# Attention PSUM bank plan: Wo·prob product moved to the value-projection banks, with the PE and ACT waits and order around it

A Trainium2 kernel in raw Bass, reviewed for correctness before it was run.

## The reference

~~~python
import numpy as np
import jax
import jax.numpy as jnp
def _softmax(x, axis=-1):
    return jax.nn.softmax(x, axis=axis)
def _gelu(x):
    return jax.nn.gelu(x, approximate=True)
def _silu(x):
    return jax.nn.silu(x)
def _sigmoid(x):
    return jax.nn.sigmoid(x)
def _layernorm(x, axis=-1, eps=1e-05):
    m = jnp.mean(x, axis=axis, keepdims=True)
    v = jnp.var(x, axis=axis, keepdims=True)
    return (x - m) / jnp.sqrt(v + eps)
def _scatter_add(tgt, idx, src, axis=0):
    return tgt.at[idx].add(src)
def _segment_sum(src, seg, n):
    return jax.ops.segment_sum(src, seg, n)
kernel_name = 'mk_xattn_ffn_d1_seqx_r4_b0bbc6'
def setup_inputs(seed: int=0):
    np.random.seed(seed)
    _w = jnp.asarray
    def _rec_inputs():
        import jax
        import jax.numpy as jnp
        _rk = jax.random.key(seed)
        x = -0.000125 + 0.9999 * jax.random.normal(jax.random.fold_in(_rk, 1), (16, 128, 1024), jnp.float32)
        _lenS = 128 - jax.random.randint(jax.random.fold_in(_rk, 7), (16,), 0, max(1, 128 // 4) + 1, jnp.int32)
        _lenS2 = 128 - jax.random.randint(jax.random.fold_in(_rk, 8), (16,), 0, max(1, 128 // 4) + 1, jnp.int32)
        _ctx_4096P = jax.random.normal(jax.random.fold_in(_rk, 11), (16, 16, 1024), jnp.float32)
        _ctx_4096c = jax.random.dirichlet(jax.random.fold_in(_rk, 511), 0.3 * jnp.ones((16,), jnp.float32), (16, 128))
        _ctx_4096t = jnp.einsum('bsk,bkd->bsd', _ctx_4096c, _ctx_4096P)
        _ctx_4096t = _ctx_4096t * jax.lax.rsqrt(jnp.mean(jnp.square(_ctx_4096t)) + 1e-12) * 0.953939
        ctx_4096 = -1.52775e-05 + 0.999936 * (_ctx_4096t + 0.3 * jax.random.normal(jax.random.fold_in(_rk, 611), (16, 128, 1024), jnp.float32))
        return (x, ctx_4096)
    x, ctx_4096 = _rec_inputs()
    def _L0_xattn_setup():
        import jax, jax.numpy as jnp
        import numpy as np
        NUM_HEADS = 8
        def _proj(W, b, x):
            return jnp.einsum('oi,bil->bol', W, x) + b[:, None]
        key = jax.random.key(seed)
        ks = jax.random.split(key, 11)
        B, D, L = (16, 128, 1024)
        s = 1.0 / np.sqrt(D).astype(np.float32)
        return {'x_query': jax.random.normal(ks[0], (B, D, L), jnp.float32), 'x_key': jax.random.normal(ks[1], (B, D, L), jnp.float32), 'x_value': jax.random.normal(ks[2], (B, D, L), jnp.float32), 'Wq': jax.random.normal(ks[3], (D, D), jnp.float32) * s, 'bq': jax.random.normal(ks[4], (D,), jnp.float32) * 0.01, 'Wk': jax.random.normal(ks[5], (D, D), jnp.float32) * s, 'bk': jax.random.normal(ks[6], (D,), jnp.float32) * 0.01, 'Wv': jax.random.normal(ks[7], (D, D), jnp.float32) * s, 'bv': jax.random.normal(ks[8], (D,), jnp.float32) * 0.01, 'Wo': jax.random.normal(ks[9], (D, D), jnp.float32) * s, 'bo': jax.random.normal(ks[10], (D,), jnp.float32) * 0.01}
    _L0_xattn_all = _L0_xattn_setup()
    _L0_xattn_in = {k: v for k, v in _L0_xattn_all.items() if k in ('Wq', 'bq', 'Wk', 'bk', 'Wv', 'bv', 'Wo', 'bo')}
    del _L0_xattn_all
    def _L0_ffn_setup():
        import jax, jax.numpy as jnp
        import numpy as np
        GROUP = 64
        def dequant_q40(w, s, out_features, in_features):
            msb = w >> 4
            lsb = (w & 15 ^ 8) - 8
            g = jnp.concatenate([msb, lsb], axis=1).reshape(-1, GROUP)
            deq = g.astype(s.dtype) * s[:, None]
            return deq.reshape(out_features, in_features)
        key = jax.random.key(seed)
        ks = jax.random.split(key, 7)
        dim, hidden = (1024, 2752)
        B, S = (2, 512)
        def packed(k, din, dout):
            return jax.random.randint(k, (din * dout // GROUP // 2, GROUP), -128, 128, dtype=jnp.int32)
        def scales(k, din, dout):
            return (jax.random.uniform(k, (din * dout // GROUP,), dtype=jnp.float32) + 0.5) * 0.01
        x = jax.random.normal(ks[0], (B, S, dim), dtype=jnp.float32)
        w1 = packed(ks[1], dim, hidden)
        s1 = scales(ks[2], dim, hidden)
        w2 = packed(ks[3], hidden, dim)
        s2 = scales(ks[4], hidden, dim)
        w3 = packed(ks[5], dim, hidden)
        s3 = scales(ks[6], dim, hidden)
        return {'x': x, 'w1': w1, 's1': s1, 'w2': w2, 's2': s2, 'w3': w3, 's3': s3}
    _L0_ffn_all = _L0_ffn_setup()
    _L0_ffn_in = {k: v for k, v in _L0_ffn_all.items() if k in ('w1', 's1', 'w2', 's2', 'w3', 's3')}
    del _L0_ffn_all
    return {'x': x, 'ctx_4096': ctx_4096, 'L0_xattn_Wq': _L0_xattn_in['Wq'], 'L0_xattn_bq': _L0_xattn_in['bq'], 'L0_xattn_Wk': _L0_xattn_in['Wk'], 'L0_xattn_bk': _L0_xattn_in['bk'], 'L0_xattn_Wv': _L0_xattn_in['Wv'], 'L0_xattn_bv': _L0_xattn_in['bv'], 'L0_xattn_Wo': _L0_xattn_in['Wo'], 'L0_xattn_bo': _L0_xattn_in['bo'], 'L0_ffn_w1': _L0_ffn_in['w1'], 'L0_ffn_s1': _L0_ffn_in['s1'], 'L0_ffn_w2': _L0_ffn_in['w2'], 'L0_ffn_s2': _L0_ffn_in['s2'], 'L0_ffn_w3': _L0_ffn_in['w3'], 'L0_ffn_s3': _L0_ffn_in['s3']}
def reference(x, ctx_4096, L0_xattn_Wq, L0_xattn_bq, L0_xattn_Wk, L0_xattn_bk, L0_xattn_Wv, L0_xattn_bv, L0_xattn_Wo, L0_xattn_bo, L0_ffn_w1, L0_ffn_s1, L0_ffn_w2, L0_ffn_s2, L0_ffn_w3, L0_ffn_s3):
    import jax
    import jax.numpy as jnp
    def _L0_xattn_ref(x_query, x_key, x_value, Wq, bq, Wk, bk, Wv, bv, Wo, bo):
        import jax, jax.numpy as jnp
        import numpy as np
        NUM_HEADS = 8
        def _proj(W, b, x):
            return jnp.einsum('oi,bil->bol', W, x) + b[:, None]
        B, D, L = x_query.shape
        h = NUM_HEADS
        Lh = L // h
        q = _proj(Wq, bq, x_query)
        k = _proj(Wk, bk, x_key)
        v = _proj(Wv, bv, x_value)
        qh = q.reshape(B, D, h, Lh).transpose(2, 0, 1, 3)
        kh = k.reshape(B, D, h, Lh).transpose(2, 0, 1, 3)
        vh = v.reshape(B, D, h, Lh).transpose(2, 0, 1, 3)
        scale = 1.0 / jnp.sqrt(jnp.asarray(Lh, x_query.dtype))
        scores = jnp.einsum('hbdk,hbek->hbde', qh, kh) * scale
        p = jax.nn.softmax(scores, axis=-1)
        xh = jnp.einsum('hbde,hbek->hbdk', p, vh)
        x = xh.transpose(1, 2, 0, 3).reshape(B, D, L)
        return _proj(Wo, bo, x)
    def _L0_ffn_ref(x, w1, s1, w2, s2, w3, s3):
        import jax, jax.numpy as jnp
        import numpy as np
        GROUP = 64
        def dequant_q40(w, s, out_features, in_features):
            msb = w >> 4
            lsb = (w & 15 ^ 8) - 8
            g = jnp.concatenate([msb, lsb], axis=1).reshape(-1, GROUP)
            deq = g.astype(s.dtype) * s[:, None]
            return deq.reshape(out_features, in_features)
        dim = x.shape[-1]
        hidden = w1.shape[0] * w1.shape[1] * 2 // dim
        W1 = dequant_q40(w1, s1, hidden, dim)
        W3 = dequant_q40(w3, s3, hidden, dim)
        W2 = dequant_q40(w2, s2, dim, hidden)
        a = jnp.einsum('bsd,hd->bsh', x, W1)
        b = jnp.einsum('bsd,hd->bsh', x, W3)
        h = jax.nn.silu(a) * b
        return jnp.einsum('bsh,dh->bsd', h, W2)
    x = x + _L0_xattn_ref(_layernorm(x, axis=-1), ctx_4096, ctx_4096, L0_xattn_Wq, L0_xattn_bq, L0_xattn_Wk, L0_xattn_bk, L0_xattn_Wv, L0_xattn_bv, L0_xattn_Wo, L0_xattn_bo)
    x = x + _L0_ffn_ref(_layernorm(x, axis=-1), L0_ffn_w1, L0_ffn_s1, L0_ffn_w2, L0_ffn_s2, L0_ffn_w3, L0_ffn_s3)
    return x
_drawn_inputs = setup_inputs
def setup_inputs(seed=0):
    import zlib
    import numpy as np
    out = dict(_drawn_inputs(seed))
    spreads = {}
    factors = {'L0_xattn_bq': 8.0, 'L0_xattn_bk': 8.0, 'L0_xattn_bv': 36.294, 'L0_xattn_bo': 8.0}
    for name, (base, spread) in spreads.items():
        noise = np.random.default_rng([zlib.crc32(name.encode()), seed]).standard_normal(out[name].shape)
        drawn = base * np.exp(spread * noise) if base else spread * noise
        out[name] = jnp.asarray(drawn.astype(out[name].dtype))
    for name, factor in factors.items():
        out[name] = (out[name] * factor).astype(out[name].dtype)
    return out
~~~

## The kernel before

This version passed the check below.

Parts that the change does not touch are left out, as marked.

~~~python
import concourse.bass as bass
from concourse import mybir
from contextlib import ExitStack
def kernel_body(nc, x, ctx_in, wq, bq, wk, bk, wv, bv, wo, bo, w1, s1, w2, s2, w3, s3, out):
    fp32, fp16, i32 = mybir.dt.float32, mybir.dt.float16, mybir.dt.int32
    ALU, ACT, AX = mybir.AluOpType, mybir.ActivationFunctionType, mybir.AxisListType
    B, D, L = x.shape
    P = 128
    H = 8
    LH = L // H
    HH = H // 2
    HL = HH * LH
    G = 64
    F = w1.shape[0] * 2 * G // L
    NT = -(-F // P)
    LAST = F - (NT - 1) * P
    K = L // P
    T = B * D
    TW = 512
    TS = T // TW
    TOK = TW // P
    YG = TOK * L // 512
    GT = TS * YG
    ROWG = F // G
    MB = L // (2 * P)
    EPS = 1e-5
    SCALE = float(LH) ** -0.5
    XS = 10
    WS = 11
    HSH = 13
    TINY = 2.0 ** -40
    LAG = YG + 1
    WARM = 48
    with ExitStack() as stack:
        def sb(name, shape, dt):
            return stack.enter_context(nc.sbuf_tensor(name, shape, dt))
        def sem(name):
            return stack.enter_context(nc.semaphore(name))
# ... lines 39 to 42 left out
        raw = sb("raw", [P, 2, 12 * G], i32)
        q_int = sb("q_int", [P, 2, L], i32)
        w_nat16 = sb("w_nat16", [P, 2, 2, L], fp16)
        s1_sb = sb("s1_sb", [P, NT - 1, 2 * K], fp32)
        s3_sb = sb("s3_sb", [P, NT - 1, 2 * K], fp32)
        s31_sb = sb("s31_sb", [P, 2 * K], fp32)
        s2_sb = sb("s2_sb", [P, 2 * MB, ROWG + 1], fp32)
        ident = sb("ident", [P, P], fp32)
        ident16 = sb("ident16", [P, P], fp16)
        wT = sb("wT", [P, 4, P], fp32)
        bq_row = sb("bq_row", [P, P], fp32)
        bk_row = sb("bk_row", [P, P], fp32)
        bv_col = sb("bv_col", [P, 1], fp32)
        bo_col = sb("bo_col", [P, 1], fp32)
        neg_half = sb("neg_half", [P, 1], fp32)
        smax = sb("smax", [P, 3], fp32)
        smax31 = sb("smax31", [P, 1], fp32)
        smax_all = sb("smax_all", [P, 3], fp32)
        pow2 = sb("pow2", [P, 3], fp32)
        winv = sb("winv", [P, 3], fp32)
        prod = sb("prod", [P, 1], fp32)
        a_scale = sb("a_scale", [P, 1], fp32)
        h_scale = sb("h_scale", [P, 1], fp32)
        y_scale = sb("y_scale", [P, 1], fp32)
        stats1 = sb("stats1", [P, 2, 6], fp32)
        stats2 = sb("stats2", [P, 2, 6], fp32)
        mv1 = sb("mv1", [P, 2], fp32)
        mv2 = sb("mv2", [P, 2], fp32)
        ln1 = sb("ln1", [P, 2], fp32)
        ln2 = sb("ln2", [P, 2], fp32)
        rstd1 = sb("rstd1", [P, 1], fp32)
        rstd2 = sb("rstd2", [P, 1], fp32)
        nb1 = sb("nb1", [P, 1], fp32)
        nb2 = sb("nb2", [P, 1], fp32)
        gate_dve = sb("gate_dve", [P, 1], fp32)
        gate_pool = sb("gate_pool", [P, 1], fp32)
        nmax = sb("nmax", [P, H], fp32)
        rsum = sb("rsum", [P, H], fp32)
        rinv = sb("rinv", [P, H], fp32)
        def part(n, count, dt=fp32):
            view = shared[:, n * L:(n + count) * L]
            return view if dt is fp32 else view.bitcast(dt)
        ctx = [part(0, 1), part(1, 1)]
        vbuf = [part(2, 1), part(3, 1)]
        xn, qT, kT, prob, wop, x2 = (part(n, 1) for n in range(4, 10))
        x2_16 = xT[:, B - 1].rearrange("p h k s -> p (h k s)")
        turned = xT[:, B - 2].rearrange("p h k s -> p (h k s)")
        x2_16_last = part(1, 1, fp16)
        w_nat = part(9, 1)
        h_hi = [part(0, 1, fp16), part(1, 1, fp16)]
        h_lo = [part(2, 1, fp16), part(3, 1, fp16)]
        silu_sb = [part(4, 1)[:, 0:TW], part(4, 1)[:, TW:2 * TW]]
        h32 = [part(5, 1)[:, 0:TW], part(5, 1)[:, TW:2 * TW]]
        w13 = [w13_even[:, :], part(6, 2, fp16)]
        w2T = [part(8, 1, fp16), part(9, 1, fp16)]
        def w13_at(slot, which, half):
            o = (2 * which + half) * L
            return w13[slot][:, o:o + L]
        def w2_at(slot, half, odd):
            return w2T[slot][:, half * L:(half + 1) * L].rearrange("p (m r c) -> p r m c", m=MB, r=2)[:, odd]
        bank = [stack.enter_context(nc.psum_tensor(f"bank{n}", [P, 512], fp32)) for n in range(8)]
        q_ps, k_ps, v_ps, s_ps = bank[0:2], bank[2:4], bank[4:6], bank[6:8]
        wop_ps, y_ps = bank[0:2], bank[2:4]
        a_ps, b_ps, o_ps, end_ps = [bank[0], bank[2]], [bank[1], bank[3]], bank[4:6], bank[6:8]
        s_scales = sem("s_scales")
        s_proj_in = sem("s_proj_in")
        s_bias_in = sem("s_bias_in")
        s_ident = sem("s_ident")
        s_projT = sem("s_projT")
        s_proj = sem("s_proj")
        s_bias = sem("s_bias")
        s_smax = sem("s_smax")
        s_smax31 = sem("s_smax31")
        s_smax_all = sem("s_smax_all")
        s_pow = sem("s_pow")
        s_sc = sem("s_sc")
        x_in = [sem("x_in0"), sem("x_in1")]
        c_in = [sem("c_in0"), sem("c_in1")]
        s_bn1, s_mv1, s_ln1, s_rstd1, s_xn = (sem(n) for n in ("s_bn1", "s_mv1", "s_ln1", "s_rstd1", "s_xn"))
        s_bn2, s_mv2, s_ln2, s_rstd2, s_x2 = (sem(n) for n in ("s_bn2", "s_mv2", "s_ln2", "s_rstd2", "s_x2"))
        s_nb1, s_nb2 = sem("s_nb1"), sem("s_nb2")
        s_q, s_k, s_v = sem("s_q"), sem("s_k"), sem("s_v")
        s_qe, s_ke, s_ve = sem("s_qe"), sem("s_ke"), sem("s_ve")
        s_score = sem("s_score")
        s_nmax = sem("s_nmax")
        s_exp = sem("s_exp")
        s_rinv = sem("s_rinv")
        s_prob = sem("s_prob")
        s_wop = sem("s_wop")
        s_wope = sem("s_wope")
        s_att = sem("s_att")
        s_res = sem("s_res")
        s_xhi, s_xlo = sem("s_xhi"), sem("s_xlo")
        s_turned = sem("s_turned")
        s_xT = sem("s_xT")
        raw_in = [sem("raw_in0"), sem("raw_in1")]
        s_unp = sem("s_unp")
        s_wf, s_whi, s_wlo = sem("s_wf"), sem("s_whi"), sem("s_wlo")
        s_turn = sem("s_turn")
        w_in = [sem("w1_in"), sem("w3_in"), sem("w2_in")]
        s_ab = sem("s_ab")
        s_silu, s_h, s_hhi, s_hlo = sem("s_silu"), sem("s_h"), sem("s_hhi"), sem("s_hlo")
        s_y = sem("s_y")
        s_acc = sem("s_acc")
        s_y_end = sem("s_y_end")
        s_acc_end = sem("s_acc_end")
        s_out = sem("s_out")
        def after(eng, s, count):
            if not (type(count) is int and count <= 0):
                eng.wait_ge(s, count)
        def num(at):
            return 2 * at[0] + at[1]
        def nxt(at):
            return (at[0], 1) if at[1] == 0 else (at[0] + 1, 0)
        def prv(at):
            return (at[0], 0) if at[1] == 1 else (at[0] - 1, 1)
        END = ((NT - 1) // 2, 1)
        def ups(n):
            return min(GT, n * 4 // 3)
        def ends(n):
            return max(0, (n - LAG) * 4 // 3)
        def is_end(at):
            return type(at[0]) is int and at == END
        def mat(at, m):
            if is_end(at) and m == 2:
# ... lines 168 to 236 left out
        def _(pool):
# ... lines 238 to 256 left out
            def scale_prob(at):
                b = num(at)
                for hf in range(2):
                    pool.wait_ge(s_rinv, 2 * b + hf + 1)
                    p = prob[:, hf * HL:(hf + 1) * HL].rearrange("p (h e) -> p h e", h=HH)
                    r = rinv[:, hf * HH:(hf + 1) * HH].unsqueeze(2).to_broadcast([P, HH, LH])
                    nc.gpsimd.tensor_tensor(p, p, r, ALU.mult).then_inc(s_prob, 1)
            def x_low(at, last=False):
# ... lines 265 to 268 left out
                nc.gpsimd.tensor_tensor(dst, x2, hi, ALU.subtract).then_inc(s_xlo, 1)
            def att_step(at, first=False, ahead=True):
                if not first:
                    rstd_2(prv(at))
                scale_prob(at)
                if ahead:
                    rstd_1(nxt(nxt(at)))
                if not first:
                    x_low(prv(at))
            def normalise_scales():
# ... lines 279 to 288 left out
            def split(at, m):
                n, slot, _ = mat(at, m)
                f = q_int[:, slot, :].bitcast(fp32)
                pool.wait_ge(s_wf, n + 1)
                before, tile = ((m + 1) % 3, num(at) + m // 2) if not is_end(at) or m < 2 else (2, num(at))
                after(pool, w_in[before], 16 * tile)
                gate()
# ... lines 296 to 300 left out
                o = t * TW
                pool.wait_ge(s_hhi, n + 1)
                nc.gpsimd.tensor_tensor(h_lo[at[1]][:, o:o + TW], h32[t % 2], h_hi[at[1]][:, o:o + TW],
                                        ALU.subtract).then_inc(s_hlo, 1)
            def ffn_step(at):
                for t in range(TS):
                    if t < 3 and not (t == 1 and is_end(nxt(at))):
                        split(nxt(at), t)
                    h_low(at, t)
            rstd_1((0, 0))
            rstd_1((0, 1))
            att_step((0, 0), first=True)
            att_step((0, 1))
            pool.wait_ge(s_smax, 5)
            nc.gpsimd.partition_all_reduce(smax_all[:, :], smax[:, :], P, bass.bass_isa.ReduceOp.max).then_inc(s_smax_all, 1)
            att_step((1, 0))
            normalise_scales()
            att_step((1, 1))
            att_step((2, 0))
            split((0, 0), 0)
            att_step((2, 1))
            split((0, 0), 1)
            with pool.Fori(3, B // 2 - 1) as u:
                att_step((u, 0))
                att_step((u, 1))
            last = B // 2 - 1
            att_step((last, 0), ahead=False)
            att_step((last, 1), ahead=False)
            rstd_2((last, 1))
            h_low((0, 0), 0)
            x_low((last, 1), last=True)
            split((0, 0), 2)
            h_low((0, 0), 1)
            split((0, 1), 0)
            h_low((0, 0), 2)
            split((0, 1), 1)
            h_low((0, 0), 3)
            split((0, 1), 2)
            ffn_step((0, 1))
            with pool.Fori(1, NT // 2 - 1) as u:
                ffn_step((u, 0))
                ffn_step((u, 1))
            ffn_step((NT // 2 - 1, 0))
        @block.scalar
        def _(act):
            def copy_v(at):
                b = num(at)
                for hf in range(2):
                    act.wait_ge(s_v, 2 * b + hf + 1)
                    after(act, s_att, 2 * (b - 1))
                    nc.scalar.activation(vbuf[at[1]][:, hf * HL:(hf + 1) * HL], v_ps[hf][:, :], ACT.Identity,
                                         bias=bv_col[:, 0:1]).then_inc(s_ve, 1)
            def exps(at):
                b = num(at)
                for h in range(H):
                    hf, o = h // HH, (h % HH) * LH
                    if h % HH == 0:
                        act.wait_ge(s_nmax, 2 * b + hf + 1)
                        after(act, s_wop, 2 * b)
                        after(act, s_rinv, 2 * b)
                    nc.scalar.activation(prob[:, h * LH:(h + 1) * LH], s_ps[hf][:, o:o + LH], ACT.Exp,
                                         bias=nmax[:, h:h + 1], accum_out=rsum[:, h:h + 1]).then_inc(s_exp, 1)
            def copy_wop(at, ps=wop_ps):
                b = num(at)
                for hf in range(2):
                    act.wait_ge(s_wop, 2 * b + hf + 1)
                    after(act, s_att, 2 * b)
                    nc.scalar.activation(wop[:, hf * HL:(hf + 1) * HL], ps[hf][:, :], ACT.Copy).then_inc(s_wope, 1)
            def x_high(at, last=False):
                b = num(at)
                act.wait_ge(s_x2, b + 1)
                after(act, s_turned, 16 * b)
                dst = (x2_16_last if last else x2_16)[:, 0:L]
                nc.scalar.activation(dst, x2, ACT.Copy).then_inc(s_xhi, 1)
            def turn_x(at, dst=turned, src=x2_16):
                b = num(at)
                act.wait_ge(s_xlo, b + 1)
                after(act, s_xT, 16 * min(b, B - 2) if type(b) is int else 16 * b)
                nc.scalar.sem_inc(s_turn, 1)
                act.dma_start(dst.rearrange("p (c s) -> p c s", s=D), src, transpose=True).then_inc(s_turned, 16)
            def place_xT(at):
                b = num(at)
                act.wait_ge(s_turned, 16 * (b + 1))
                act.dma_start(xT[:, bass.ds(b, 1)].rearrange("p b h k s -> p (b h k s)"), turned).then_inc(s_xT, 16)
            def norm(b, s_nb, nb, r, dst, s_free, used, s_done):
                after(act, s_free, used)
                act.wait_ge(s_nb, b + 1)
                nc.scalar.activation(dst, acc[:, bass.ds(b, 1), :].rearrange("p a l -> p (a l)"), ACT.Identity,
                                     bias=nb[:, 0:1], scale=r[:, 0:1]).then_inc(s_done, 1)
            def norm_1(at):
                norm(num(at), s_nb1, nb1, rstd1, xn, s_q, 2 * num(at), s_xn)
            def norm_2(at):
                norm(num(at), s_nb2, nb2, rstd2, x2, s_xlo, num(at), s_x2)
            def att_step(at, first=False, last=False, ahead=True, placed=True):
                exps(at)
                if not first:
                    norm_2(prv(at))
                if placed:
                    place_xT(prv(prv(at)))
                if not last:
                    copy_v(nxt(at))
                if not first:
                    x_high(prv(at))
                copy_wop(at)
                if ahead:
                    norm_1(nxt(nxt(at)))
                if not first:
                    turn_x(prv(at))
            def weight_slot(at, m):
                n, slot, _ = mat(at, m)
                i = num(at)
                if m < 2:
                    after(act, s_ab, TS * (i - 1))
                    dst = w13[at[1]][:, 2 * m * L:2 * (m + 1) * L]
                else:
                    after(act, s_y, GT * (i - 1))
                    dst = w2T[at[1]]
                act.wait_ge(s_wlo, n + 1)
                nc.scalar.sem_inc(s_turn, 1)
                act.dma_start(dst.rearrange("p (c r) -> p c r", r=P), w_nat16[:, slot, :, :].rearrange("p h l -> p (h l)"),
                              transpose=True).then_inc(w_in[m], 16)
            def silu(at, t):
                n = TS * num(at) + t
                act.wait_ge(s_ab, n + 1)
                after(act, s_h, n - 1)
                if is_end(at):
                    nc.scalar.activation(silu_sb[t % 2][0:LAST], a_ps[t % 2][LAST:P, :], ACT.Silu,
                                         scale=a_scale[LAST:P, 0:1]).then_inc(s_silu, 1)
                else:
                    nc.scalar.activation(silu_sb[t % 2], a_ps[t % 2][:, :], ACT.Silu, scale=a_scale[:, 0:1]).then_inc(s_silu, 1)
            def h_high(at, t):
                rows = slice(0, LAST if is_end(at) else P)
                act.wait_ge(s_h, TS * num(at) + t + 1)
                after(act, s_y, GT * (num(at) - 1))
                nc.scalar.activation(h_hi[at[1]][rows, t * TW:(t + 1) * TW], h32[t % 2][rows], ACT.Copy).then_inc(s_hhi, 1)
            def ffn_step(at):
                for t in range(TS):
                    silu(at, t)
                    if t == 0:
                        weight_slot(at, 2)
                    elif t < 3 and not is_end(at) and not (t == 2 and is_end(nxt(at))):
                        weight_slot(nxt(at), t - 1)
                    h_high(at, t)
            for n, w in enumerate((wk, wv, wq, wo)):
                act.dma_start(w_nat[:, n * P:(n + 1) * P], w).then_inc(s_proj_in, 16)
            act.wait_ge(s_projT, 4)
            for n in range(4):
                nc.scalar.activation(wT[:, n, :], bank[6][:, n * P:(n + 1) * P], ACT.Copy).then_inc(s_proj, 1)
            act.wait_ge(s_bias_in, 16 * 4)
            norm_1((0, 0))
            copy_v((0, 0))
            norm_1((0, 1))
            att_step((0, 0), first=True, placed=False)
            att_step((0, 1), placed=False)
            with act.Fori(1, B // 2 - 1) as u:
                att_step((u, 0))
                att_step((u, 1))
            last = B // 2 - 1
            weight_slot((0, 0), 0)
            weight_slot((0, 0), 1)
            att_step((last, 0), ahead=False)
            exps((last, 1))
            norm_2((last, 0))
            place_xT((last - 1, 1))
            copy_wop((last, 1), ps=bank[2:4])
            x_high((last, 0))
            turn_x((last, 0))
            act.wait_ge(s_pow, 8)
            silu((0, 0), 0)
            h_high((0, 0), 0)
            norm_2((last, 1))
            silu((0, 0), 1)
            x_high((last, 1), last=True)
            h_high((0, 0), 1)
            turn_x((last, 1), dst=x2_16, src=x2_16_last)
            act.wait_ge(s_att, 2 * B)
            weight_slot((0, 0), 2)
            silu((0, 0), 2)
            weight_slot((0, 1), 0)
            h_high((0, 0), 2)
            weight_slot((0, 1), 1)
            silu((0, 0), 3)
            h_high((0, 0), 3)
            ffn_step((0, 1))
            with act.Fori(1, NT // 2 - 1) as u:
                ffn_step((u, 0))
                ffn_step((u, 1))
            ffn_step((NT // 2 - 1, 0))
            ffn_step(END)
        @block.tensor
        def _(pe):
            def cols(n, w=P):
                return slice(n * w, (n + 1) * w)
            def project(at):
                b = num(at)
                pe.wait_ge(c_in[at[1]], 16 * (at[0] + 1))
                for hf in range(2):
                    after(pe, s_res, 2 * (b - 2) + hf + 1)
                    for h in range(HH):
                        mm = nc.tensor.matmul(k_ps[hf][:, cols(h)], ctx[at[1]][:, cols(hf * HH + h)], wT[:, 0, :], start=True, stop=True)
                    mm.then_inc(s_k, 1)
                for hf in range(2):
                    after(pe, s_ve, 2 * (b - 1) + hf + 1)
                    nc.tensor.matmul(v_ps[hf][:, :], wT[:, 1, :], ctx[at[1]][:, cols(hf, HL)], start=True, stop=True).then_inc(s_v, 1)
                pe.wait_ge(s_xn, b + 1)
                for hf in range(2):
                    after(pe, s_wope, 2 * (b - 2) + hf + 1)
                    for h in range(HH):
                        mm = nc.tensor.matmul(q_ps[hf][:, cols(h)], xn[:, cols(hf * HH + h)], wT[:, 2, :], start=True, stop=True)
                    mm.then_inc(s_q, 1)
            def scores(at):
                b = num(at)
                for hf in range(2):
                    pe.wait_ge(s_qe, 2 * b + hf + 1)
                    pe.wait_ge(s_ke, 2 * b + hf + 1)
                    after(pe, s_exp, H * (b - 1) + HH * (hf + 1))
                    for h in range(HH):
                        c = cols(hf * HH + h)
                        mm = nc.tensor.matmul(s_ps[hf][:, cols(h)], qT[:, c], kT[:, c], start=True, stop=True)
                    mm.then_inc(s_score, 1)
            def wo_prob(at, last, ps=wop_ps):
                b = num(at)
                for hf in range(2):
                    pe.wait_ge(s_prob, 2 * b + hf + 1)
                    if not last:
                        pe.wait_ge(s_qe, 2 * (b + 1) + hf + 1)
                    for h in range(HH):
                        mm = nc.tensor.matmul(ps[hf][:, cols(h)], prob[:, cols(hf * HH + h)], wT[:, 3, :], start=True, stop=True)
                    mm.then_inc(s_wop, 1)
            def attend(at, last, ps=y_ps):
                b = num(at)
                for hf in range(2):
                    pe.wait_ge(s_wope, 2 * b + hf + 1)
                    pe.wait_ge(s_ve, 2 * b + hf + 1)
                    if not last:
                        pe.wait_ge(s_ke, 2 * (b + 1) + hf + 1)
                    for h in range(HH):
                        c = cols(hf * HH + h)
                        mm = nc.tensor.matmul(ps[hf][:, cols(h)], wop[:, c], vbuf[at[1]][:, c], start=True, stop=True)
                    mm.then_inc(s_att, 1)
            def att_step(at, first=False):
                scores(at)
                project(nxt(at))
                wo_prob(at, last=False)
                attend(at, last=False)
            def product(dst, w_hi, w_lo, t, k):
                dst = dst[:, :].rearrange("p (b s) -> p b s", s=D)
                x_hi, x_lo = (xT[:, t * TOK:(t + 1) * TOK, half, k, :] for half in range(2))
                nc.tensor.matmul(dst, w_hi, x_hi, start=(k == 0), stop=False)
                nc.tensor.matmul(dst, w_hi, x_lo, start=False, stop=False)
                return nc.tensor.matmul(dst, w_lo, x_hi, start=False, stop=(k == K - 1))
            def gate_up(at, t, piece):
                n = TS * num(at) + t
                m, part_of = piece // 4, piece % 4
                dst = (a_ps, b_ps)[m][t % 2]
                if t == 0 and part_of == 0:
                    pe.wait_ge(w_in[m], 16 * (num(at) + 1))
                if piece == 0:
                    after(pe, s_h, n - 1)
                for k in range(2 * part_of, 2 * part_of + 2):
                    mm = product(dst, w13_at(at[1], m, 0)[:, cols(k)], w13_at(at[1], m, 1)[:, cols(k)], t, k)
                if piece == 7:
                    mm.then_inc(s_ab, 1)
            def down(at, t, g):
                n = GT * num(at) + YG * t + g
                if t == 0 and g == 0:
                    pe.wait_ge(w_in[2], 16 * (num(at) + 1))
                if g == 0:
                    pe.wait_ge(s_hlo, TS * num(at) + t + 1)
                after(pe, s_acc, n if t == g == 0 else n - 1)
                tok, odd = cols(t * TOK + g // 2), g % 2
                dst = o_ps[g % 2][:, :].rearrange("p (m c) -> p m c", m=MB)
                hi, lo = h_hi[at[1]], h_lo[at[1]]
                nc.tensor.matmul(dst, hi[:, tok], w2_at(at[1], 0, odd), start=True, stop=False)
                nc.tensor.matmul(dst, hi[:, tok], w2_at(at[1], 1, odd), start=False, stop=False)
                nc.tensor.matmul(dst, lo[:, tok], w2_at(at[1], 0, odd), start=False, stop=True).then_inc(s_y, 1)
            def gate_up_end(t, k):
                if t == 0 and k == 0:
                    pe.wait_ge(w_in[0], 16 * NT)
                if k == 0:
                    pe.wait_ge(s_h, TS * (NT - 1) + t - 1)
                mm = product(a_ps[t % 2], w13_at(1, 0, 0)[:, cols(k)], w13_at(1, 0, 1)[:, cols(k)], t, k)
                if k == K - 1:
                    mm.then_inc(s_ab, 1)
            def down_end(n):
                if n == 0:
                    pe.wait_ge(w_in[2], 16 * NT)
                if n % YG == 0:
                    pe.wait_ge(s_hlo, TS * (NT - 1) + n // YG + 1)
                after(pe, s_acc_end, n - 1)
                tok, odd = cols(n // 2), n % 2
                dst = end_ps[n % 2][:, :].rearrange("p (m c) -> p m c", m=MB)
                nc.tensor.matmul(dst, h_hi[1][:, tok], w2_at(1, 0, odd), start=True, stop=False)
                nc.tensor.matmul(dst, h_hi[1][0:LAST, tok], w2_at(1, 1, odd)[0:LAST], start=False, stop=True).then_inc(s_y_end, 1)
            def ffn_step(at):
                for t in range(TS):
                    for piece in range(8):
                        gate_up(at, t, piece)
                        down(prv(at), t, piece)
            def gate_up_all(at, t):
                pe.wait_ge(s_xT, 16 * min(TOK * (t + 1), B - 2))
                if t == TS - 1:
                    pe.wait_ge(s_turned, 16 * B)
                for piece in range(8):
                    gate_up(at, t, piece)
            pe.wait_ge(s_ident, 4)
            for n in range(WARM):
                nc.tensor.matmul(bank[7][:, cols(n % 4)], ident16[:, :], ident16[:, :], start=True, stop=True)
            pe.wait_ge(s_proj_in, 16 * 4)
            for n in range(4):
                nc.tensor.transpose(bank[6][:, cols(n)], w_nat[:, cols(n)], ident[:, :]).then_inc(s_projT, 1)
            pe.wait_ge(s_proj, 4)
            project((0, 0))
            att_step((0, 0), first=True)
            att_step((0, 1))
            with pe.Fori(1, B // 2 - 1) as u:
                att_step((u, 0))
                att_step((u, 1))
            last = B // 2 - 1
            att_step((last, 0))
            scores((last, 1))
            pe.wait_ge(s_wope, 2 * (B - 1))
            gate_up_all((0, 0), 0)
            pe.wait_ge(s_res, 2 * (B - 1))
            wo_prob((last, 1), last=True, ps=bank[2:4])
            attend((last, 1), last=True, ps=bank[6:8])
            gate_up_all((0, 0), 1)
            gate_up_all((0, 0), 2)
            gate_up_all((0, 0), 3)
            ffn_step((0, 1))
            with pe.Fori(1, NT // 2 - 1) as u:
                ffn_step((u, 0))
                ffn_step((u, 1))
            ffn_step((NT // 2 - 1, 0))
            for n in range(GT + 1):
                for piece in range(ups(n), ups(n + 1)):
                    gate_up_end(piece // YG, piece % YG)
                if n < GT:
                    down(prv(END), n // YG, n % YG)
                for group in range(ends(n), ends(n + 1)):
                    down_end(group)
        @block.vector
        def _(dve):
            def gate():
                nc.vector.memset(gate_dve[:, :], 0.0)
            def stats(b, src, st, mv, ln, s_bn, s_mv, s_ln, scale):
                gate()
                for hf in range(2):
                    nc.vector.bn_stats(st[:, hf, :], src[:, hf * 512:(hf + 1) * 512]).then_inc(s_bn, 1)
                dve.wait_ge(s_bn, 2 * (b + 1))
                gate()
                nc.vector.bn_aggr(mv[:, :], st[:, :, :]).then_inc(s_mv, 1)
                dve.wait_ge(s_mv, b + 1)
                nc.vector.tensor_scalar(ln[:, 0:1], mv[:, 0:1], -1.0, None, ALU.mult).then_inc(s_ln, 1)
                nc.vector.tensor_scalar(ln[:, 1:2], mv[:, 1:2], EPS, scale, ALU.add, ALU.mult).then_inc(s_ln, 1)
            def x_row(b):
                return acc[:, bass.ds(b, 1), :].rearrange("p a l -> p (a l)")
            def stats_1(at):
                b = num(at)
                dve.wait_ge(x_in[at[1]], 16 * (at[0] + 1))
                after(dve, s_nb1, b)
                stats(b, x_row(b), stats1, mv1, ln1, s_bn1, s_mv1, s_ln1, 1.0)
            def stats_2(at):
                b = num(at)
                dve.wait_ge(s_res, 2 * (b + 1))
                after(dve, s_nb2, b)
                stats(b, x_row(b), stats2, mv2, ln2, s_bn2, s_mv2, s_ln2, 2.0 ** (-2 * XS))
            def copy_q(at, hf):
                b = num(at)
                dve.wait_ge(s_q, 2 * b + hf + 1)
                bias = bq_row[:, :].unsqueeze(1).to_broadcast([P, HH, P])
                nc.vector.scalar_tensor_tensor(out=qT[:, hf * HL:(hf + 1) * HL].rearrange("p (h o) -> p h o", h=HH),
                                               in0=q_ps[hf][:, :].rearrange("p (h o) -> p h o", h=HH), scalar=SCALE,
                                               in1=bias, op0=ALU.mult, op1=ALU.add).then_inc(s_qe, 1)
            def copy_k(at, hf):
                b = num(at)
                dve.wait_ge(s_k, 2 * b + hf + 1)
                bias = bk_row[:, :].unsqueeze(1).to_broadcast([P, HH, P])
                nc.vector.tensor_tensor(kT[:, hf * HL:(hf + 1) * HL].rearrange("p (h o) -> p h o", h=HH),
                                        k_ps[hf][:, :].rearrange("p (h o) -> p h o", h=HH), bias, ALU.add).then_inc(s_ke, 1)
            def maxes(at):
                b = num(at)
                for hf in range(2):
                    dve.wait_ge(s_score, 2 * b + hf + 1)
                    after(dve, s_exp, H * b)
                    nc.vector.tensor_reduce(nmax[:, hf * HH:(hf + 1) * HH], s_ps[hf][:, :].rearrange("p (h e) -> p h e", h=HH),
                                            AX.X, ALU.max, negate=True).then_inc(s_nmax, 1)
            def invert(at, hf):
                b = num(at)
                dve.wait_ge(s_exp, H * b + HH * (hf + 1))
                after(dve, s_prob, 2 * b)
                nc.vector.reciprocal(rinv[:, hf * HH:(hf + 1) * HH], rsum[:, hf * HH:(hf + 1) * HH]).then_inc(s_rinv, 1)
            def residual(at, ps=y_ps):
                b = num(at)
                for hf in range(2):
                    dve.wait_ge(s_att, 2 * b + hf + 1)
                    after(dve, s_xn, b + 1)
                    xs = x_row(b)[:, hf * HL:(hf + 1) * HL]
                    nc.vector.scalar_tensor_tensor(out=xs, in0=ps[hf][:, :], scalar=bo_col[:, 0:1], in1=xs,
                                                   op0=ALU.add, op1=ALU.add).then_inc(s_res, 1)
            def att_step(at, first=False, ahead=True, between=None):
                maxes(at)
                if not first:
                    stats_2(prv(at))
                for hf in range(2):
                    invert(at, hf)
                    copy_k(nxt(at), hf)
                if ahead:
                    stats_1(nxt(nxt(at)))
                for hf in range(2):
                    copy_q(nxt(at), hf)
                if between:
                    between()
# ... lines 714 to 782 left out
            def ffn_step(at):
                for t in range(TS):
                    if t < 3 and not (t == 1 and is_end(nxt(at))):
                        weights(nxt(at), t)
                    for g in range(YG):
                        add_y(prv(at), t, g)
                    make_h(at, t)
            def largest_scales():
                dve.wait_ge(s_scales, 16 * (4 + MB))
                for n, s_sb in enumerate((s1_sb[:, :, :], s3_sb[:, :, :])):
                    nc.vector.tensor_reduce(smax[:, n:n + 1], s_sb, AX.XY, ALU.max, apply_absolute_value=True).then_inc(s_smax, 1)
            def largest_scales_2():
                nc.vector.tensor_reduce(smax[:, 2:3], s2_sb[:, :, 0:ROWG], AX.XY, ALU.max, apply_absolute_value=True).then_inc(s_smax, 1)
                nc.vector.tensor_reduce(smax31[:, :], s31_sb[:, :], AX.X, ALU.max, apply_absolute_value=True).then_inc(s_smax31, 1)
                dve.wait_ge(s_smax31, 1)
                dve.wait_ge(s_smax, 3)
# ... lines 799 to 825 left out
            for hf in range(2):
                copy_q((0, 0), hf)
            att_step((0, 0), first=True, between=largest_scales)
            att_step((0, 1), between=largest_scales_2)
            att_step((1, 0), between=powers)
# ... lines 831 to 842 left out
            weights((0, 0), 2)
            residual((last, 1), ps=bank[6:8])
            stats_2((last, 1))
            make_h((0, 0), 0)
# ... lines 847 to 866 left out
_INS = ['x', 'ctx_4096', 'L0_xattn_Wq', 'L0_xattn_bq', 'L0_xattn_Wk', 'L0_xattn_bk', 'L0_xattn_Wv', 'L0_xattn_bv',
        'L0_xattn_Wo', 'L0_xattn_bo', 'L0_ffn_w1', 'L0_ffn_s1', 'L0_ffn_w2', 'L0_ffn_s2', 'L0_ffn_w3', 'L0_ffn_s3']
def kernel(**inputs):
# ... lines 870 to 875 left out
    for name in _INS:
        a = _np.ascontiguousarray(inputs[name])
        arrays[f"in_{name}_dram"] = a
        args.append(nc.dram_tensor(f"in_{name}_dram", a.shape, _mybir.dt.from_np(a.dtype), kind="ExternalInput").ap())
    shape = inputs['x'].shape
    args.append(nc.dram_tensor("out_0_dram", shape, _mybir.dt.float32, kind="ExternalOutput").ap())
# ... lines 882 to 885 left out
~~~

## The change

The Wo·prob product leaves the query banks and shares banks 4 and 5 with the value projection, so the query projection of the next batch no longer has a wait of its own for a Wo·prob copy. The value copy moves up in the ACT step, because Wo·prob now needs the value banks emptied. In the tail, the last Wo·prob uses its ordinary banks, and it and the last attend run right after the first gate/up tile. The wait on the previous residual moves down to the point where banks 2 and 3 are taken again.

~~~diff
--- before.py
+++ after.py
@@ -101,9 +101,9 @@
         def w2_at(slot, half, odd):
             return w2T[slot][:, half * L:(half + 1) * L].rearrange("p (m r c) -> p r m c", m=MB, r=2)[:, odd]
         bank = [stack.enter_context(nc.psum_tensor(f"bank{n}", [P, 512], fp32)) for n in range(8)]
         q_ps, k_ps, v_ps, s_ps = bank[0:2], bank[2:4], bank[4:6], bank[6:8]
-        wop_ps, y_ps = bank[0:2], bank[2:4]
+        wop_ps, y_ps = bank[4:6], bank[2:4]
         a_ps, b_ps, o_ps, end_ps = [bank[0], bank[2]], [bank[1], bank[3]], bank[4:6], bank[6:8]
         s_scales = sem("s_scales")
         s_proj_in = sem("s_proj_in")
         s_bias_in = sem("s_bias_in")
@@ -359,14 +359,14 @@
                         after(act, s_wop, 2 * b)
                         after(act, s_rinv, 2 * b)
                     nc.scalar.activation(prob[:, h * LH:(h + 1) * LH], s_ps[hf][:, o:o + LH], ACT.Exp,
                                          bias=nmax[:, h:h + 1], accum_out=rsum[:, h:h + 1]).then_inc(s_exp, 1)
-            def copy_wop(at, ps=wop_ps):
+            def copy_wop(at):
                 b = num(at)
                 for hf in range(2):
                     act.wait_ge(s_wop, 2 * b + hf + 1)
                     after(act, s_att, 2 * b)
-                    nc.scalar.activation(wop[:, hf * HL:(hf + 1) * HL], ps[hf][:, :], ACT.Copy).then_inc(s_wope, 1)
+                    nc.scalar.activation(wop[:, hf * HL:(hf + 1) * HL], wop_ps[hf][:, :], ACT.Copy).then_inc(s_wope, 1)
             def x_high(at, last=False):
                 b = num(at)
                 act.wait_ge(s_x2, b + 1)
                 after(act, s_turned, 16 * b)
@@ -392,14 +392,14 @@
             def norm_2(at):
                 norm(num(at), s_nb2, nb2, rstd2, x2, s_xlo, num(at), s_x2)
             def att_step(at, first=False, last=False, ahead=True, placed=True):
                 exps(at)
+                if not last:
+                    copy_v(nxt(at))
                 if not first:
                     norm_2(prv(at))
                 if placed:
                     place_xT(prv(prv(at)))
-                if not last:
-                    copy_v(nxt(at))
                 if not first:
                     x_high(prv(at))
                 copy_wop(at)
                 if ahead:
@@ -461,9 +461,9 @@
             att_step((last, 0), ahead=False)
             exps((last, 1))
             norm_2((last, 0))
             place_xT((last - 1, 1))
-            copy_wop((last, 1), ps=bank[2:4])
+            copy_wop((last, 1))
             x_high((last, 0))
             turn_x((last, 0))
             act.wait_ge(s_pow, 8)
             silu((0, 0), 0)
@@ -499,13 +499,12 @@
                     for h in range(HH):
                         mm = nc.tensor.matmul(k_ps[hf][:, cols(h)], ctx[at[1]][:, cols(hf * HH + h)], wT[:, 0, :], start=True, stop=True)
                     mm.then_inc(s_k, 1)
                 for hf in range(2):
-                    after(pe, s_ve, 2 * (b - 1) + hf + 1)
+                    after(pe, s_wope, 2 * (b - 2) + hf + 1)
                     nc.tensor.matmul(v_ps[hf][:, :], wT[:, 1, :], ctx[at[1]][:, cols(hf, HL)], start=True, stop=True).then_inc(s_v, 1)
                 pe.wait_ge(s_xn, b + 1)
                 for hf in range(2):
-                    after(pe, s_wope, 2 * (b - 2) + hf + 1)
                     for h in range(HH):
                         mm = nc.tensor.matmul(q_ps[hf][:, cols(h)], xn[:, cols(hf * HH + h)], wT[:, 2, :], start=True, stop=True)
                     mm.then_inc(s_q, 1)
             def scores(at):
@@ -517,16 +516,16 @@
                     for h in range(HH):
                         c = cols(hf * HH + h)
                         mm = nc.tensor.matmul(s_ps[hf][:, cols(h)], qT[:, c], kT[:, c], start=True, stop=True)
                     mm.then_inc(s_score, 1)
-            def wo_prob(at, last, ps=wop_ps):
+            def wo_prob(at, last):
                 b = num(at)
                 for hf in range(2):
                     pe.wait_ge(s_prob, 2 * b + hf + 1)
                     if not last:
-                        pe.wait_ge(s_qe, 2 * (b + 1) + hf + 1)
+                        pe.wait_ge(s_ve, 2 * (b + 1) + hf + 1)
                     for h in range(HH):
-                        mm = nc.tensor.matmul(ps[hf][:, cols(h)], prob[:, cols(hf * HH + h)], wT[:, 3, :], start=True, stop=True)
+                        mm = nc.tensor.matmul(wop_ps[hf][:, cols(h)], prob[:, cols(hf * HH + h)], wT[:, 3, :], start=True, stop=True)
                     mm.then_inc(s_wop, 1)
             def attend(at, last, ps=y_ps):
                 b = num(at)
                 for hf in range(2):
@@ -618,13 +617,12 @@
                 att_step((u, 1))
             last = B // 2 - 1
             att_step((last, 0))
             scores((last, 1))
-            pe.wait_ge(s_wope, 2 * (B - 1))
             gate_up_all((0, 0), 0)
+            wo_prob((last, 1), last=True)
+            attend((last, 1), last=True, ps=bank[6:8])
             pe.wait_ge(s_res, 2 * (B - 1))
-            wo_prob((last, 1), last=True, ps=bank[2:4])
-            attend((last, 1), last=True, ps=bank[6:8])
             gate_up_all((0, 0), 1)
             gate_up_all((0, 0), 2)
             gate_up_all((0, 0), 3)
             ffn_step((0, 1))
~~~

## The check

The check is the build for the chip, then a run in the instruction-level simulator with its race detector on. The run must end, and the outputs must be finite and agree with the reference within bounds. The ways it can end:

A. it passes
B. a data race: two accesses to the same memory (SBUF, PSUM or DRAM) that nothing orders, a PSUM bank conflict among them
C. a semaphore race: a wait that different increments can meet, or an increment or clear that is not ordered with a wait and can change what the wait sees
D. deadlock or hang: instructions wait on each other for ever, whether the build finds the cycle, the simulator stops, or the run times out
E. NaN or inf turns up in an output or on the way
F. wrong values: finite, but they differ from the reference by more than the check allows
G. a read of memory that was never written or still holds another tile's data, or an access out of bounds
H. the build refuses the kernel: no space, an operand or instruction that the hardware rules do not allow, or a check of the builder such as low-precision accumulation
I. the chip stops the program with an error

## The review, before the run

**Banks 4 and 5 (v and wop), steady state.** The PE order is `scores(b)`, `project(b+1)`, `wo_prob(b)`, `attend(b)`.
- wop(b) overwrites v(b+1) after `pe.wait_ge(s_ve, 2 * (b + 1) + hf + 1)`. Safe.
- v(b+2) overwrites wop(b) after `after(pe, s_wope, 2 * (b - 2) + hf + 1)`, which for batch b+2 means 2b+hf+1. Safe.
- For b ≥ 2, v(b) is also ordered behind the copy of v(b-1), because wop(b-2) lies between them and waited for it.

**Banks 4 and 5, first trips.** This is the place that deserves the least trust.
- Batches 0 and 1 have no wop between their v writes. `project((0, 1))` runs inside `att_step((0, 0))`, before `wo_prob((0, 0))`.
- With b = 1 the new counts are 2·(-1)+0+1 = -1 and 2·(-1)+1+1 = 0. `after` drops both, since `type(count) is int and count <= 0`.
- The removed line `after(pe, s_ve, 2 * (b - 1) + hf + 1)` gave 1 and 2 here. It was the edge from `copy_v((0, 0))` to the second v matmul.

Other paths that could replace that edge:
- `scores((0, 0))` waits for s_qe and s_ke, both incremented by DVE. DVE's `copy_q` waits for s_q and `copy_k` for s_k, which are PE increments.
- The q matmuls of batch 0 waited for s_xn ≥ 1. That is `norm_1((0, 0))`, which ACT issues before `copy_v((0, 0))`.
- The first s_xn count that implies `copy_v((0, 0))` is 2, from `norm_1((0, 1))`. `project((0, 1))` waits for it only after its v matmuls.
- s_res counts for b = 1 are also -1 and 0, so they are dropped. c_in[1] is a first load. The omitted DVE and sync set-up has no evident reason to wait on s_ve.

So the PE write of v(1) into banks 4 and 5 and the ACT read of v(0) from them are unordered. In time the copy probably ends first: ACT needs two 512-column activations, while PE goes through q, a DVE copy, scores and k. The values would then be right, but a happens-before check still reports the pair. The skill's PSUM page says the hardware does not arbitrate a TensorE write against a ScalarE read of one bank and quadrant.

**Banks 0 and 1 (q alone).** q(b) overwrites q(b-1). `scores(b-1)` waited for s_qe of b-1 earlier in PE order, b = 1 included. Safe without s_wope.

**Banks 2 and 3 (k and y).** Unchanged. For b = 1, `scores((0, 0))` waits for s_ke, which is the cover that v lacks.

**Tail.**
- Removing `pe.wait_ge(s_wope, 2 * (B - 1))` is safe. Gate/up tile 0 uses banks 0 and 1, whose last content is q(15), and `scores((last, 1))` waited for s_qe 31 and 32.
- wop(15) goes over wop(14). `attend(14)` already waited for s_wope 29 and 30.
- `attend(15)` into banks 6 and 7 follows s_prob 32, hence s_rinv and all exps.
- Gate/up tile 1 takes banks 2 and 3 after s_res 30, so y(14) has been read.
- `down` takes banks 4 and 5 after `attend(15)` waited for s_wope 32.

**Deadlock.** `copy_v(b+1)` now precedes `norm_2(b-1)` on ACT. It needs v(b+1), which needs residual(b-1) and wope(b-1), both from the previous step. Neither depends on `norm_2(b-1)`. `wo_prob(b)` needs s_ve(b+1), which ACT gives before `copy_wop(b)`. In the tail, `copy_wop(15)` waits behind gate/up tile 0, as before. No cycle found.

**SBUF reuse.** vbuf is guarded by `after(act, s_att, 2 * (b - 1))`, prob by s_wop, wop by s_att. All still hold.

**Semaphore counts.** No increment was added or removed, and each changed wait is on a monotonic count from one engine.

**Shapes, dtypes, numerics.** The wop tile has the same shape in its new banks and each group still starts with `start=True`. Nothing new.

Chances: A 0.14, B 0.78, C 0.01, D 0.03, E 0.01, F 0.01, G 0.01, H 0.005, I 0.005.

Forecast: B

## The result

The version failed with a data race.

~~~text
PsumBankConflict: PSUM bank conflict (core 0): PE WRITE(bank4) and the earlier Activation READ(bank4) both use PSUM bank 4, partitions 0-31, and nothing orders them: the earlier instruction is Activation instruction #10 and engine PE is only synchronized with Activation instructions through #9. Two engines may not access one 2048-byte PSUM bank within the same 32-partition quadrant at the same time, reads included and whether or not their bytes overlap (here partitions 0-127 on Activation and 0-127 on PE): the bank is one single-ported RAM per partition and the hardware does not arbitrate. On trn2 the NEFF runs to completion and NRT reports TRAINIUM_NC_ERROR_TYPE_PSUM_COLLISION (NRT_EXEC_COMPLETED_WITH_ERR, code 1004), a colliding read can return corrupted data and a colliding Activation or DVE write is mostly dropped; measured for every pairing of a PE write, an Activation read or write and a DVE read or write in one block, clean across quadrants and across banks. Order the two with a semaphore wait, or put them on different banks. (neuron-cc's scheduler fences such pairs, in a pass concourse does not run; Tile serializes the accesses to each PSUM bank.)
Prior Instruction I-680 : ACT Activation wait:S[s_v]>=1 out=[dt.float32@shared_set+2048:[[10240, 128], [1, 512]]] in=[dt.float32@bank4_set:[[512, 128], [1, 512]], dt.float32@bv_col_set:[[1, 128], [1, 1]], 1, 0] func=ActivationFunctionType.Identity  update:S[s_ve]++1
Current Instruction I-1361 :  PE Matmult out=[dt.float32@bank4_set:[[512, 128], [1, 512]]] in=[dt.float32@shared_set+1024:[[10240, 128], [1, 512]], dt.float32@wT_set+128:[[512, 128], [1, 128]]] start_tensor_calc=True stop_tensor_calc=True tile_size=(128, 128) tile_position=(0, 0)  update:S[s_v]++1
~~~

## The repair

A later version passed the same check. Against the failing version:

~~~diff
--- before.py
+++ after.py
@@ -494,18 +494,19 @@
             def project(at):
                 b = num(at)
                 pe.wait_ge(c_in[at[1]], 16 * (at[0] + 1))
                 for hf in range(2):
                     after(pe, s_res, 2 * (b - 2) + hf + 1)
                     for h in range(HH):
                         mm = nc.tensor.matmul(k_ps[hf][:, cols(h)], ctx[at[1]][:, cols(hf * HH + h)], wT[:, 0, :], start=True, stop=True)
                     mm.then_inc(s_k, 1)
                 for hf in range(2):
+                    after(pe, s_ve, 2 * (b - 1) + hf + 1)
                     after(pe, s_wope, 2 * (b - 2) + hf + 1)
                     nc.tensor.matmul(v_ps[hf][:, :], wT[:, 1, :], ctx[at[1]][:, cols(hf, HL)], start=True, stop=True).then_inc(s_v, 1)
                 pe.wait_ge(s_xn, b + 1)
                 for hf in range(2):
                     for h in range(HH):
                         mm = nc.tensor.matmul(q_ps[hf][:, cols(h)], xn[:, cols(hf * HH + h)], wT[:, 2, :], start=True, stop=True)
                     mm.then_inc(s_q, 1)
             def scores(at):
                 b = num(at)
~~~

## Why

The fault is one exchanged wait in `project`. Before the v matmul, the change put `after(pe, s_wope, 2 * (b - 2) + hf + 1)` where `after(pe, s_ve, 2 * (b - 1) + hf + 1)` had stood.

From batch 2 on, the new wait covers the old one through a chain. v(b) waits for the copy of wop(b-2). The matmuls of wop(b-2) waited on `pe.wait_ge(s_ve, 2 * (b + 1) + hf + 1)`, evaluated at b-2, which means the copies of v(b-1). For b = 2 the counts are s_wope 1 and 2, and wop(0) waited for s_ve 3 and 4.

Batch 1 has no such link, because no wop(-1) exists. The counts are 2·(-1)+0+1 = -1 and 2·(-1)+1+1 = 0. `after` emits nothing when `type(count) is int and count <= 0`. The removed line would have waited for s_ve 1 and 2.

The events in code order:

1. PE writes v(0) into banks 4 and 5 in `project((0, 0))`.
2. ACT runs `norm_1((0, 0))`, then reads those banks in `copy_v((0, 0))`.
3. PE passes `pe.wait_ge(s_xn, b + 1)` at count 1, which proves `norm_1((0, 0))` and no later ACT instruction. It then runs q(0), `scores((0, 0))` and k(1).
4. PE issues v(1) into bank 4. The next s_xn wait, count 2, would prove `copy_v((0, 0))`, but it comes after the v matmuls.

The message names this pair. The prior instruction waits on `S[s_v]>=1`, reads bank4 and writes `shared_set+2048`, which is `vbuf[0]`. The current one reads `shared_set+1024`, which is `ctx[1]`, and `wT_set+128`, which is `wT[:,1,:]`. That is v(1), first half.

"Through #9" also fits a count: four DMAs, four `wT` copies and `norm_1((0, 0))` make nine, and the first half of `copy_v((0, 0))` is the tenth. This assumes that DMAs are numbered, that waits are not and that the count starts at 1, which the message does not say.

The repair is one added line, `after(pe, s_ve, 2 * (b - 1) + hf + 1)`, ahead of the kept s_wope wait. At b = 1 it waits for 1 and 2, so the write follows the read. This cures the fault by adding the missing edge. At b = 0 it emits nothing, and from batch 2 on it restates what the chain already gives. The s_wope wait is kept: v(b) also overwrites wop(b-2), an order that `attend` of batch b-2, earlier in PE order, already gives by waiting for the same s_wope counts.

The rest of the change is kept whole in the passing version: the earlier `copy_v`, the `s_ve` wait in `wo_prob`, the freed q banks and the tail order. None of it caused this failure.

Bank 5 lacks the same edge for the second half; the tool stopped at bank 4 first. Whether the two accesses overlapped in simulated time is not shown. The message calls the read the earlier access and says that nothing orders the two.

## On a chip

The skill's PSUM page says the hardware does not arbitrate a TensorE write and a ScalarE read in one bank and quadrant: an overlap raises `PSUM_COLLISION`, and the read mostly returns wrong data. Here PE still has q(0), a DVE copy, the scores and k(1) to get through while ACT makes the copy, so the two may seldom meet; nothing shown measures that gap, and nothing in the code guarantees it.

## The review in hindsight

The review was right in letter, place and mechanism. The deciding step was to work out the new counts for the first trips: "With b = 1 the new counts are 2·(-1)+0+1 = -1 and 2·(-1)+1+1 = 0. `after` drops both". It then tried other paths that might carry the edge (s_qe, s_ke, s_xn, s_res, c_in). It found that s_xn stops one instruction short, at `norm_1((0, 0))`, which agrees with the tool's "only synchronized with Activation instructions through #9".

It also separated the steady state, where the chain through wop holds, from the start, where it does not. Its remark that the copy "probably ends first" is an estimate that the result neither confirms nor refutes. Its safe findings on the other banks and the tail agree with the repaired version, which kept those lines and passed.

## What to carry to other kernels

When a direct wait is replaced by one whose cover runs through an earlier stage, work out the count for the first trips as well as the steady state. A count of zero or less orders nothing, and the stage that would carry the order may not exist yet. When a PSUM bank gains a second user, list every consecutive pair of users, the start-up pairs included, and name the wait that orders each pair. The skill's PSUM page asks for such ordering by bank and quadrant, reads included.
